# A change to a kernel

A Trainium2 kernel in raw Bass. Each change is traced through the code before it is run; then its result is given, and at the end why.

## The inputs

The reference program's inputs, by name, type and shape:

~~~text
x: float32 [64, 32, 256]
ctx_1024: float32 [64, 257, 256]
mask_BxS2_bf1: bool [64, 257]
L0_xattn_ln_x_g: float32 [256]
L0_xattn_ln_x_b: float32 [256]
L0_xattn_ln_l_g: float32 [256]
L0_xattn_ln_l_b: float32 [256]
L0_xattn_qn_g: float32 [64]
L0_xattn_kn_g: float32 [64]
L0_xattn_Wq: float32 [256, 1024]
L0_xattn_Wkv: float32 [256, 2048]
L0_xattn_Wout: float32 [1024, 256]
L0_xattn_bout: float32 [256]
L0_attn_Wq: float32 [256, 256]
L0_attn_Wk: float32 [256, 256]
L0_attn_Wv: float32 [256, 256]
L0_attn_Wo: float32 [256, 256]
L0_attn_qn_w: float32 [16]
L0_attn_kn_w: float32 [16]
L0_ffn_gate_w: float32 [256, 64]
L0_ffn_shared_gate_w: float32 [256, 1]
L0_ffn_shared_gate_up_w: float32 [256, 1024]
L0_ffn_shared_down_w: float32 [512, 256]
L0_ffn_expert_gate_up_w: float32 [64, 256, 256]
L0_ffn_expert_down_w: float32 [64, 128, 256]
L1_xattn_wq: float32 [256, 16, 64]
L1_xattn_wk: float32 [256, 16, 64]
L1_xattn_wv: float32 [256, 16, 64]
L1_xattn_wo: float32 [16, 64, 256]
L1_xattn_bo: float32 [256]
L1_attn_c_attn_w: float32 [768, 256]
L1_attn_c_attn_b: float32 [768]
L1_attn_q2l_w: float32 [32, 16]
L1_attn_q2l_b: float32 [32]
L1_attn_kv2l_w: float32 [32, 16]
L1_attn_kv2l_b: float32 [32]
L1_attn_l2o_w: float32 [16, 32]
L1_attn_l2o_b: float32 [16]
L1_attn_wqk_w: float32 [32, 32]
L1_attn_wqk_b: float32 [32]
L1_attn_cproj_w: float32 [256, 256]
L1_attn_cproj_b: float32 [256]
L1_ffn_weight: float32 [256, 256]
L1_ffn_aux_weight1: float32 [256, 256]
L1_ffn_aux_weight2: float32 [256, 256]
L1_ffn_bias: float32 [256]
~~~

## The kernel

This version passes the check below. Parts that the changes do not touch are left out, as marked.

~~~python
from collections import namedtuple
from contextlib import ExitStack, contextmanager
import numpy as np
import concourse.bass as bass
from concourse import mybir
F32 = mybir.dt.float32
BF16 = mybir.dt.bfloat16
U32 = mybir.dt.uint32
F32R = mybir.dt.float32r
U8 = mybir.dt.uint8
ALU = mybir.AluOpType
ACT = mybir.ActivationFunctionType
AX = mybir.AxisListType
P = 128
B, S, D = 64, 32, 256
NT = B * S // P
BT = P // S
FC = D // P
H, DH = 16, 64
# ... lines 20 to 27 left out
HC = H // BT
# ... lines 29 to 36 left out
class Kit:
    def __init__(self, nc, ctx, dram):
        self.nc, self.dram, self.used = nc, dram, []
        self.all = ctx.enter_context(nc.psum_tensor("banks", [P, 8, 512], F32))
        self.bank = [self.all[:, 2 * i:2 * i + 2, :] for i in range(4)]
        self.X = ctx.enter_context(nc.sbuf_tensor("residual", [P, NT, D], F32))
        self.ident = ctx.enter_context(nc.sbuf_tensor("ident", [P, P], F32))
# ... lines 44 to 57 left out
    def semaphore(self, name):
        self.used.append(self.nc.alloc_semaphore(name=name))
        return self.used[-1]
    def psum(self, i):
        return self.bank[i // 2][:, i % 2, :]
    def buffers(self, stack, **shapes):
        made = {}
        for name, (shape, dtype) in shapes.items():
            made[name] = stack.enter_context(self.nc.sbuf_tensor(f"{name}_{self.nc.next_id()}", shape, dtype))
        return named(made)
    def sems(self, stage, names):
        return named({n: self.semaphore(f"{stage}_{n}") for n in names.split()})
# ... lines 70 to 76 left out
def row_stats(nc, dve, rows, stats, mean_var, stats_done, aggr_done, base=0):
# ... lines 78 to 88 left out
        self.kit, self.nc = kit, kit.nc
# ... lines 90 to 103 left out
    def ready(self, dve, count=1):
        dve.wait_ge(self.s.rstd, count)
    def rows(self, out, n, rstd=None):
# ... lines 107 to 119 left out
def past(engine, sem, value):
    if not isinstance(value, int) or value > 0:
        engine.wait_ge(sem, value)
class KeyedFront:
    RB, QB, KEYS = 4, 4, 4
    ROWS = KF * P
    TAIL = S + LEFT
    NK = ROWS + TAIL
    def __init__(self, kit, stack, stage, weights):
        self.kit, self.weights = kit, weights
        ROWS, NK = self.ROWS, self.NK
        self.m = kit.buffers(
            stack, q=([P, self.QB, NP_, S], F32), kT=([P, 2, NP_, NK], F32), mask=([P, 2, NK], BF16), one=([P, P], BF16), tails=([P, 2, D], F32R),
            raw=([P, 2, KF, D], F32), stats=([P, KF, 6], F32), mv=([P, 2, KF, 2], F32), rstd=([P, 2, KF], F32), rows=([P, self.RB, KF, D], F32),
# ... lines 134 to 140 left out
    def raw(self, engine, n, j):
# ... lines 142 to 147 left out
    def stack(self, engine, n, j):
        d = self.kit.dram
        for at, rows in ((0, d.lat_hi_b[n]), (S, d.lat_lo_b[n]), (2 * S, d.lat_hi_b[n]), (PARTS * S, d.last_parts[n])):
            engine.dma_start(self.m.tails[at:at + rows.shape[0], j % 2, :].bitcast(F32), rows).then_inc(self.stack_in[j % 2], 16)
def keyed_vector(front, dve):
    kit, nc, m, s, wk = front.kit, front.kit.nc, front.m, front.s, front.weights.mk
    RB, KEYS, ROWS, NK = front.RB, front.KEYS, front.ROWS, front.NK
# ... lines 155 to 180 left out
    def keys(n, k, i, banks=key_bank):
# ... lines 182 to 191 left out
def keyed_pool(front, pool):
    kit, nc, m, s, wk = front.kit, front.kit.nc, front.m, front.s, front.weights.mk
    RB, KEYS, ROWS, NK = front.RB, front.KEYS, front.ROWS, front.NK
# ... lines 195 to 210 left out
def keyed_scalar(front, act):
    kit, nc, m, s, wk = front.kit, front.kit.nc, front.m, front.s, front.weights.mk
    RB, KEYS, ROWS, NK = front.RB, front.KEYS, front.ROWS, front.NK
# ... lines 214 to 237 left out
def keyed_tensor(front, pe):
    kit, nc, m, s, wk = front.kit, front.kit.nc, front.m, front.s, front.weights.mk
    RB, KEYS, ROWS, NK = front.RB, front.KEYS, front.ROWS, front.NK
# ... lines 241 to 250 left out
    def keys(n, k, i, banks=key_bank):
# ... lines 252 to 298 left out
def latent_queries(kit, cross, front, ahead):
    nc, d = kit.nc, kit.dram
    X = kit.X
# ... lines 302 to 306 left out
    with kit.stage() as st:
        m = kit.buffers(
            st, stats=([P, NT + 1, 6], F32), mv=([P, NT, 2], F32), r1=([P, NT], F32), var2=([P, NT], F32), r2=([P, NT], F32), r=([P, NT], F32),
# ... lines 310 to 313 left out
            qT=([P, 2, BT, NP_, S], F32), kT=([P, 2, BT, NP_, S], F32), last=([B, D], F32), mvl=([B, 1, 2], F32), rl=([B, 1], F32),
# ... lines 315 to 317 left out
        s = kit.sems("lat", "w_in wk_in last_in valid_in half set ident16 stats aggr eps r1 r1sq var2 r2 r gain cent ln_ready hi lo lnT_ps lnT k_ps k_sq k_copied kss "
                     "q_ps q_sq q_copied qss rq_scaled rq rk_scaled rk qh kh qT_ps qT_low qT_high kT_ps kT last_cent passed lastn last_hi last3 lastT_ps lastT kl_ps kl_sq "
                     "kl_copied kl_ss rkl_scaled rkl klh klT_ps klT masked mask_out last_out sel_in high split")
        x_in = kit.several("lat", "x_in", XP)
        ln_stored, qT_stored, kT_stored = kit.pair("lat", "ln_stored"), kit.pair("lat", "qT_stored"), kit.pair("lat", "kT_stored")
        def past(engine, sem, value):
            if not isinstance(value, int) or value > 0:
                engine.wait_ge(sem, value)
        with nc.Block(no_gpsimd_drain=True) as block:
# ... lines 327 to 380 left out
            def _(dve):
# ... lines 382 to 426 left out
                def scaled(rows, inverse, done):
                    nc.vector.tensor_tensor(rows.rearrange("p (h e) -> p h e", h=H), rows.rearrange("p (h e) -> p h e", h=H),
                                            inverse.unsqueeze(2).to_broadcast([rows.shape[0], H, DH]), ALU.mult).then_inc(done, 1)
                def queries(n, k):
                    dve.wait_ge(s.rq, n + 1)
                    dve.wait_ge(s.q_copied, n + 1)
                    scaled(m.q[:, k, :], m.rq[:, k, :], s.qh)
# ... lines 434 to 437 left out
                def queries_T(n, k, stores):
                    dve.wait_ge(qT_stored[k], stores * 16)
                    dve.wait_ge(s.qT_ps, n * 2 + 1)
                    nc.vector.tensor_scalar(m.qT[:, k, :, 0:HP, :], kit.psum(6).rearrange("p (a b t) -> p b a t", a=HP, b=BT), m.gain[:, 2:3], None, ALU.mult).then_inc(s.qT_low, 1)
# ... lines 442 to 591 left out
            def _(act):
# ... lines 593 to 614 left out
                def queries_T(n, k, stores):
                    act.wait_ge(qT_stored[k], stores * 16)
                    act.wait_ge(s.qT_ps, n * 2 + 2)
                    nc.scalar.activation(m.qT[:, k, :, HP:NP_, :], kit.psum(7).rearrange("p (a b t) -> p b a t", a=HP, b=BT), ACT.Identity, scale=m.gain[:, 2:3]).then_inc(s.qT_high, 1)
                def keys_T(n, k, stores):
                    act.wait_ge(kT_stored[k], stores * 16)
                    for i, bank in enumerate((1, 6)):
                        act.wait_ge(s.kT_ps, n * 2 + (i + 1))
                        nc.scalar.copy(m.kT[:, k, :, i * HP:(i + 1) * HP, :], kit.psum(bank).rearrange("p (a b t) -> p b a t", a=HP, b=BT)).then_inc(s.kT, 1)
# ... lines 624 to 681 left out
            def _(pe):
# ... lines 683 to 696 left out
                def queries(n, k):
                    pe.wait_ge(s.lnT, n + 1)
                    past(pe, s.q_copied, n)
                    product(m.lnT[:, k], P, 4, m.wq, s.q_ps)
# ... lines 701 to 707 left out
                def queries_T(n, k):
                    pe.wait_ge(s.qh, n + 1)
                    past(pe, s.kT, n * 2)
                    columns(m.q[:, k, 0:HP * P], 6, P, s.qT_ps)
                    past(pe, s.qT_high, n)
                    columns(m.q[:, k, HP * P:INNER], 7, P, s.qT_ps)
                def keys_T(n, k):
                    pe.wait_ge(s.kh, n + 1)
                    columns(m.key[:, k, 0:HP * P], 1, P, s.kT_ps)
                    pe.wait_ge(s.qT_low, n + 1)
                    columns(m.key[:, k, HP * P:INNER], 6, P, s.kT_ps)
# ... lines 719 to 787 left out
class CrossWeights:
    def __init__(self, kit, stack, stage, keyed):
        self.kit, self.keyed = kit, keyed
        self.m = kit.buffers(stack, wv=([P, FC, INNER], F32), wo=([P, NP_, D], F32), bo=([P, D], F32))
        if keyed:
            self.mk = kit.buffers(stack, wk_hi=([P, FC, INNER], F32R), wk_lo=([P, FC, INNER], F32R), sel=([P, 2, P], BF16),
                                  g_x=([P, D], F32), b_x=([P, D], F32), heads=([P, 2, S], F32))
            self.loaded, self.count = kit.semaphore(f"{stage}_loaded"), 16 * 6
        else:
            self.mp = kit.buffers(stack, wkT=([P, NP_, D], F32))
            self.first, self.first_count = kit.semaphore(f"{stage}_first"), 16 * 2
            self.loaded, self.count = kit.semaphore(f"{stage}_loaded"), 16 * 2
# ... lines 800 to 814 left out
def cross_keyed(kit, stage, weights, front, plain, after):
    nc, d = kit.nc, kit.dram
    X, wm, wk = kit.X, weights.m, weights.mk
    RB, QB, KEYS, ROWS, TAIL, NK = front.RB, front.QB, front.KEYS, front.ROWS, front.TAIL, front.NK
# ... lines 819 to 822 left out
    with kit.stage() as st:
        own = kit.buffers(
            st, oT=([P, NP_, GT], F32), mix=([P, FC, H, GT], F32), r_hi=([P, 2, KF, D], F32R), r_lo=([P, 2, KF, D], F32R),
            score=([P, HC, NK], F32), top=([P, HC], F32), ntop=([P, HC], F32), mass=([P, HC], F32), rmass=([P, HC], F32),
# ... lines 827 to 830 left out
        score, prob_bank, mix_bank = [kit.psum(i) for i in range(HC)], [kit.psum(i) for i in range(KF + 1)], [kit.psum(3), kit.psum(4)]
# ... lines 832 to 836 left out
        LAST = NG - 1
# ... lines 838 to 842 left out
        with nc.Block(no_gpsimd_drain=True) as block:
# ... lines 844 to 1040 left out
            def _(pe):
                f = keyed_tensor(front, pe)
                def scores(n, k, j, loads):
# ... lines 1044 to 1049 left out
                    for c in range(HC):
                        at = slice(c * S, c * S + 1)
# ... lines 1052 to 1104 left out
                def tile_heads(t):
                    done = LAST * GB + (t + 1) * (GB // 2)
# ... lines 1107 to 1168 left out
def cross_plain(kit, stage, kept, weights, plain, norm, turning, after):
    nc, d = kit.nc, kit.dram
    X, wm, wkT = kit.X, weights.m, weights.mp.wkT
    RB, TB = 4, 4
    HALF = HC // 2
    GN = GT // P
    with kit.memory() as st:
        with ExitStack() as before:
            rotary = RotaryProducts(kit, before, turning)
        m = kit.buffers(
            st, mix=([P, FC, H, GT], F32), qT=([P, NP_, GT], F32), qk=([P, FC, GB, H, S], F32),
# ... lines 1180 to 1190 left out
        score, spread = kit.bank[0:2], kit.bank[2]
        ALL = range(GN)
        def turn(g):
# ... lines 1194 to 1198 left out
        def past(engine, sem, value):
            if value > 0:
                engine.wait_ge(sem, value)
# ... lines 1202 to 1206 left out
        with nc.Block(no_gpsimd_drain=True) as block:
# ... lines 1208 to 1226 left out
            def _(dve):
# ... lines 1228 to 1247 left out
                def queries_T(u, i, tiles):
                    dve.wait_ge(s.q_ps, u * 4 + i)
                    nc.vector.tensor_scalar(m.qT[:, 2 * i - 2:2 * i, span(tiles)], kit.psum(7).rearrange("p (a t) -> p a t", a=2)[:, :, span(tiles)],
                                            DH ** -0.5, None, ALU.mult).then_inc(s.q_dve, 1)
# ... lines 1252 to 1265 left out
                def queries(g):
                    for i in range(1, H, 2):
                        dve.wait_ge(s.qk_ps, g * H + (i + 1))
                        nc.vector.tensor_copy(m.qk[:, :, :, i, :], kit.psum(i % 6).rearrange("p (f b q) -> p f b q", f=FC, b=GB)).then_inc(s.qk_dve, 1)
# ... lines 1270 to 1328 left out
            def _(pool):
# ... lines 1330 to 1339 left out
                def bias(g):
# ... lines 1341 to 1393 left out
            def _(act):
# ... lines 1395 to 1397 left out
                def queries_T(u, i, tiles):
                    act.wait_ge(s.q_ps, u * 4 + i)
                    nc.scalar.mul(m.qT[:, 2 * i - 2:2 * i, span(tiles)], kit.psum(6).rearrange("p (a t) -> p a t", a=2)[:, :, span(tiles)], DH ** -0.5).then_inc(s.q_act, 1)
# ... lines 1401 to 1413 left out
                def mixed(n, j):
                    for f, done in enumerate((s.mix0, s.mix1)):
                        act.wait_ge(s.mix_ps, n * FC + (f + 1))
                        nc.scalar.activation(m.mix[:, f, :, j * S:(j + 1) * S], kit.bank[3][:, f, :].rearrange("p (h q) -> p h q", h=H), ACT.Identity,
                                             bias=m.rowsT[:, n % TB, f, CTX - 1:CTX]).then_inc(done, 1)
                def queries(g):
                    for i in range(0, H, 2):
                        act.wait_ge(s.qk_ps, g * H + (i + 1))
                        nc.scalar.copy(m.qk[:, :, :, i, :], kit.psum(i % 6).rearrange("p (f b q) -> p f b q", f=FC, b=GB)).then_inc(s.qk_act, 1)
# ... lines 1423 to 1462 left out
            def _(pe):
# ... lines 1464 to 1472 left out
                def queries_T(u, i, tiles, n):
                    pe.wait_ge(s.xlT, u + 1)
                    past(pe, (s.mix0, s.mix1)[(i - 1) % 2], n)
                    if i > 2:
                        pe.wait_ge((s.q_act, s.q_dve)[(i - 1) % 2], u * 2 + 1)
                    elif i == 2:
                        past(pe, s.q_dve, u * 2)
                    for pr in (2 * i - 2, 2 * i - 1):
                        for f in range(FC):
                            mm = nc.tensor.matmul(kit.psum(7 - i % 2)[:, pr % 2 * GT + tiles.start * P:pr % 2 * GT + tiles.stop * P], plain.queries[:, f, pr * P:(pr + 1) * P],
                                                  m.xlT[:, f, span(tiles)], start=(f == 0), stop=(f == FC - 1), skip_group_check=True)
                    mm.then_inc(s.q_ps, 1)
# ... lines 1485 to 1517 left out
                def queries(g):
                    for pr in range(NP_):
                        if pr % 2 == 0:
                            pe.wait_ge((s.q_act, s.q_dve)[pr // 2 % 2], turn(g) * 2 + pr // 4 + 1)
                        for i in (2 * pr, 2 * pr + 1):
                            if i >= 6:
                                pe.wait_ge(s.qk_dve if i % 2 else s.qk_act, g * (H // 2) + (i // 2 - 2))
                            elif i >= 4:
                                past(pe, s.p_lo, (g * GB - 2) * KF + i - 3)
                            else:
                                past(pe, s.p, g * (GB * HC) + (i + 1 - HC))
                        for f in range(FC):
                            for half in range(2):
                                at = slice(half * DH, (half + 1) * DH)
                                mm = nc.tensor.matmul(kit.psum((2 * pr + half) % 6)[:, f * GT:(f + 1) * GT], wkT[at, pr, f * P:(f + 1) * P], m.qT[at, pr, :],
                                                      start=True, stop=True)
                                if f == FC - 1:
                                    mm.then_inc(s.qk_ps, 1)
                    pe.wait_ge(s.qk_act, (g + 1) * (H // 2))
                    pe.wait_ge(s.qk_dve, (g + 1) * (H // 2))
# ... lines 1538 to 1557 left out
                def step(g, j, n, inside, more):
                    if inside:
# ... lines 1560 to 1562 left out
                        if more and j == 6:
                            queries_T(turn(g + 1), 1, ALL, n)
                            queries_T(turn(g + 1), 2, ALL, n)
# ... lines 1566 to 1569 left out
                        if more and j == 5:
                            pe.wait_ge(s.xlT, turn(g + 1) + 1)
                        if more and j == 6:
                            pe.wait_ge(s.q_act, turn(g + 1) * 2 + 1)
                            pe.wait_ge(s.q_dve, turn(g + 1) * 2 + 1)
                        mix(n)
                    elif more:
                        queries_T(turn(g + 1), 3, ALL, n)
                        queries_T(turn(g + 1), 4, ALL, n)
                        queries(g + 1)
# ... lines 1580 to 1589 left out
                for tile in ALL:
                    rows_T(0, range(tile, tile + 1), 0)
                    for i in range(1, 5):
                        queries_T(tile, i, range(tile, tile + 1), 0)
                pe.wait_ge(rotary.s.ready, 3)
                pe.wait_ge(weights.first, weights.first_count)
                queries(0)
                scores(0, 0)
                scores(0, 1)
                pe.wait_ge(weights.loaded, weights.count)
                groups(step, project)
class PlainWeights:
# ... lines 1602 to 1612 stand in the diff
        m, d = self.m, self.kit.dram
        for i, w in enumerate((d.WqT, d.WkT0, d.WvT)):
            engine.dma_start(m.w[:, :, i * D:(i + 1) * D], w.rearrange("(f p) n -> p f n", p=P)).then_inc(self.loaded, 16)
# ... lines 1616 to 1622 stand in the diff
    rotary = True
    def __init__(self, kit, stack):
        self.kit = kit
        self.m = kit.buffers(
            stack, wo=([P, FC, D], F32), bo=([P, D], F32), cos=([P, 16], F32), sin=([P, 2, 16], F32), causal=([P, S], F32), wqk=([P, P], F32), wqkb=([P, 1], F32),
            w=([P, FC, QKV], F32), b=([P, QKV], BF16))
        self.zeroed, self.loaded, self.count = kit.semaphore("rotary_zeroed"), kit.semaphore("rotary_loaded"), 16 * (5 + 8)
    def zero(self, pool):
        self.kit.nc.gpsimd.memset(self.m.wqk[:], 0.0).then_inc(self.zeroed, 1)
        self.kit.nc.gpsimd.memset(self.m.b[:], 0.0).then_inc(self.zeroed, 1)
    def load(self, engine):
# ... lines 1634 to 1637 left out
        engine.wait_ge(self.zeroed, 2)
        for j in range(4):
            engine.dma_start(m.wqk[32 * j:32 * j + 32, 32 * j:32 * j + 32], d.wqkT).then_inc(self.loaded, 16)
            engine.dma_start(m.wqkb[32 * j:32 * j + 32, :], d.wqkb.unsqueeze(1)).then_inc(self.loaded, 16)
class RotaryProducts:
    def __init__(self, kit, stack, weights):
        self.kit, self.out = kit, weights
        self.m = kit.buffers(
            stack, cw=([P, 6, D], F32), cb=([P, 6], F32), rep=([P, 2, 32], F32), bd=([P, 2, 8, 32], F32), blk=([P, P], F32),
            kvr=([32, 8, 16], F32), lor=([32, 8, 16], F32), kvb=([32, 1], F32), qlb=([P, 32], F32), klb=([P, 32], F32), lob=([P, 16], F32),
            cbb=([P, 6, P], F32), bdv=([P, P], F32), kvbb=([32, P], F32), b=([P, QKV], F32), rest=([P, QKV], F32), high=([P, QKV], BF16), mid=([P, QKV], BF16))
        self.count = 16 * 11
        self.s = kit.sems("rotary_w", "loaded m2_ps bd bdv cbb out_ps out0 out1 ready high rest mid parts")
    def load(self, engine):
        m, d, s = self.m, self.kit.dram, self.s
        for src, dst in ((d.kvb.unsqueeze(1), m.kvb[:]), (d.kv2l.unsqueeze(1).to_broadcast([32, 8, 16]), m.kvr[:]), (d.l2oT.unsqueeze(1).to_broadcast([32, 8, 16]), m.lor[:]),
                         (d.blk, m.blk[:]), (d.cw.rearrange("(c p) n -> p c n", p=P), m.cw[:])):
            engine.dma_start(dst, src).then_inc(s.loaded, 16)
        for i, src in enumerate((d.q2lT, d.kv2lT)):
            engine.dma_start(m.rep[:, i], src.unsqueeze(0).to_broadcast([8, 16, 32])).then_inc(s.loaded, 16)
        for src, dst in ((d.cb, m.cb[:]), (d.q2lb.partition_broadcast(P), m.qlb[:]), (d.kvb.partition_broadcast(P), m.klb[:]), (d.l2ob.partition_broadcast(P), m.lob[:])):
            engine.dma_start(dst, src).then_inc(s.loaded, 16)
    def take(self, dve):
        nc, kit, m, s, w = self.kit.nc, self.kit, self.m, self.s, self.out.m.w
        dve.wait_ge(s.loaded, self.count)
        for i in range(2):
            nc.vector.tensor_tensor(m.bd[:, i], m.rep[:, i].unsqueeze(1).to_broadcast([P, 8, 32]), m.blk[:].rearrange("p (j e) -> p j e", e=16)[:, :, 0:1].to_broadcast([P, 8, 32]), ALU.mult).then_inc(s.bd, 1)
# ... lines 1665 to 1673 left out
        nc, kit, s, w = self.kit.nc, self.kit, self.s, self.out.m.w
# ... lines 1675 to 1679 left out
        nc, kit, m, s = self.kit.nc, self.kit, self.m, self.s
# ... lines 1681 to 1687 left out
    def high(self, act):
        nc, m, s, bias = self.kit.nc, self.m, self.s, self.out.m.b
# ... lines 1690 to 1698 left out
    def mid(self, act):
        nc, m, s, bias = self.kit.nc, self.m, self.s, self.out.m.b
        act.wait_ge(s.rest, 1)
        nc.scalar.copy(m.mid[:], m.rest[:]).then_inc(s.mid, 1)
        nc.scalar.copy(bias[32:33, :], m.rest[32:33, :]).then_inc(s.parts, 1)
    def low(self, dve):
        nc, m, s, bias = self.kit.nc, self.m, self.s, self.out.m.b
        dve.wait_ge(s.mid, 1)
        dve.wait_ge(s.rest, 1)
        dve.wait_ge(self.out.zeroed, 2)
        nc.vector.tensor_tensor(bias[64:65, :], m.rest[64:65, :], m.mid[64:65, :], ALU.subtract).then_inc(s.parts, 1)
    def products(self, pe):
        nc, kit, m, s = self.kit.nc, self.kit, self.m, self.s
# ... lines 1712 to 1733 left out
def self_attention(kit, stage, weights, norm, ahead, extra, after):
    nc = kit.nc
    X = kit.X
    rotary, wm = weights.rotary, weights.m
    LS = S ** -0.5
# ... lines 1739 to 1759 stand in the diff
            return h % BT * HC + h // BT
        def past(engine, sem, value):
            if value > 0:
                engine.wait_ge(sem, value)
        def steps(step):
            for n in range(-6, NT + 1):
                step(n, lambda i: 0 <= n + i < NT)
        with nc.Block(no_gpsimd_drain=True) as block:
# ... lines 1768 to 1771 left out
            def _(dve):
                norm.ready(dve, NG - 1)
                def rows(n):
                    past(dve, s.xlT_ps, n - 1)
                    norm.rows(m.xl[:, n % 2, :], n).then_inc(s.xl, 1)
                def key_sums(n):
                    dve.wait_ge(s.sq, n + 1)
# ... lines 1779 to 1805 stand in the diff
                    dve.wait_ge(s.top, n + 1)
                    past(dve, s.p, n)
                    nc.vector.tensor_tensor(m.score[:].rearrange("p (a c) k -> p a c k", a=BT), score,
                                            m.top[:].rearrange("p (a c) -> p a c", a=BT).unsqueeze(3).to_broadcast([P, BT, HC, S]), ALU.subtract).then_inc(s.shift, 1)
                def softmax(n):
# ... lines 1811 to 1815 left out
                    nc.vector.tensor_tensor(m.prob[:], m.prob[:], m.rmass[:].unsqueeze(2).to_broadcast([P, H, S]), ALU.mult).then_inc(s.prob, 1)
# ... lines 1817 to 1826 left out
                def step(n, has):
                    if n == -4:
                        constants()
                    if has(1):
                        shifted(n + 1)
                    if has(-1):
                        add(n - 1)
                    if has(1):
                        softmax(n + 1)
                    if has(6):
                        if n + 6 == NT - GN:
                            norm.ready(dve, NG)
# ... lines 1839 to 1844 stand in the diff
                        else:
                            key_sums(n + 4)
                    if n == -2:
                        for t in range(NT - GN, NT):
                            norm.tile(dve, t)
                def constants():
                    dve.wait_ge(weights.loaded, weights.count)
                    if rotary:
# ... lines 1853 to 1859 stand in the diff
                def inner(n):
                    if rotary:
                        pool.wait_ge(s.lat, n * 2 + 2)
                        past(pool, s.qk, n)
                        lat, turn = (x[:].rearrange("p h (i e) -> p h i e", e=2) for x in (r.lat, r.turn))
                        for e in range(2):
                            nc.gpsimd.tensor_tensor(turn[:, :, :, e], lat[:, :, :, 1 - e], wm.sin[:, e, :].unsqueeze(1).to_broadcast([P, 2 * H, 16]), ALU.mult).then_inc(s.turned, 1)
                    else:
                        pool.wait_ge(s.ss, n + 1)
                        past(pool, s.qk, n - 1)
                        inv_root(nc, pool, kit.neg_half[:, 0:2 * H], r.rss[:, n % 2, :], r.ss[:], 1.0 / 16, float(np.finfo(np.float32).eps), ALU.add, s.scaled, n + 1, s.rss)
                def bias(n):
                    pool.wait_ge(s.xl, n + 1)
                    nc.gpsimd.tensor_tensor(X[:, n, :], X[:, n, :], wm.bo[:], ALU.add).then_inc(s.biased, 1)
                def step(n, has):
                    if rotary and has(2):
                        bias(n + 2)
                    if has(4):
                        inner(n + 4)
                    if n == 0:
                        norm.root(pool, NT - GN, GN, NG - 1)
                    if has(-2) and n % GN == 1:
                        after.root(pool, n - 3, GN, (n - 3) // GN)
                if rotary:
                    nc.gpsimd.memset(r.one[:], 1.0).then_inc(s.one, 1)
# ... lines 1885 to 1895 stand in the diff
                def rows_T(n):
                    act.wait_ge(s.xlT_ps, n + 1)
                    past(act, s.qk_ps, (n - 1) * (2 if rotary else 1))
                    nc.scalar.copy(m.xlT[:, n % 2].rearrange("p f t -> p (f t)"), kit.psum(0)[:, 0:D]).then_inc(s.xlT, 1)
                def inner(n):
                    if rotary:
                        past(act, s.turned, n * 2)
                        for i in range(2):
                            act.wait_ge(s.qk_ps, n * 2 + i + 1)
                            if i == 1:
                                act.wait_ge(s.cosed, n * 2 + 1)
                            nc.scalar.copy(r.lat[:, i * H:(i + 1) * H, :], kit.psum(2 + i).rearrange("p (h l) -> p h l", h=H)).then_inc(s.lat, 1)
                    else:
                        act.wait_ge(s.qk_ps, n + 1)
                        past(act, s.ss, n)
                        nc.scalar.activation(r.sq[:], kit.psum(2), ACT.Square).then_inc(s.sq, 1)
                        past(act, s.qk, n - 1)
                        nc.scalar.copy(r.raw[:, n % 2], kit.psum(2)).then_inc(s.raw, 1)
# ... lines 1914 to 1944 stand in the diff
                    nc.scalar.activation(m.prob[:].rearrange("p h k -> p (h k)"), m.score[:].rearrange("p h k -> p (h k)"), ACT.Exp).then_inc(s.p, 1)
                def mix_T(n):
                    act.wait_ge(s.y_ps, n + 1)
# ... lines 1948 to 1965 stand in the diff
                    if extra is not None and n == -4:
                        extra.first_copy(act)
                    if extra is not None and n == -3:
                        extra.second_copy(act)
                steps(step)
            @block.tensor
            def _(pe):
                def rows_T(n):
                    pe.wait_ge(s.xl, n + 1)
                    past(pe, s.xlT, n)
                    for f in range(FC):
                        mm = nc.tensor.transpose(kit.psum(0)[:, f * P:(f + 1) * P], m.xl[:, n % 2, f * P:(f + 1) * P], kit.ident[:])
                    mm.then_inc(s.xlT_ps, 1)
                def product(out, n, columns, bias):
                    if rotary:
                        nc.tensor.matmul(out, r.one[:], wm.b[:, columns], start=True, stop=False)
                    for f in range(FC):
                        mm = nc.tensor.matmul(out, m.xlT[:, n % 2, f, :], w[:, f, columns], start=(f == 0 and not rotary), stop=(f == FC - 1))
                    return mm
                def values(n):
                    pe.wait_ge(s.xlT, n + 1)
                    past(pe, s.x_add, n - 4)
                    past(pe, s.v, n * 2)
# ... lines 1989 to 2023 stand in the diff
                            pe.wait_ge(s.masked, 1)
# ... lines 2025 to 2034 stand in the diff
                    pe.wait_ge(s.pT, n + 1)
                    if more:
                        pe.wait_ge(s.shift, n + 2)
                    for f in range(FC):
                        for i in range(2):
                            for a in range(BT):
                                for b in range(BT):
                                    rows, part, h = slice(b * S, (b + 1) * S), slice(a * S, (a + 1) * S), f * 2 * BT + 2 * a + i
                                    mm = nc.tensor.matmul(mixed[part, b, f, :], m.v[rows, n % VB, h, :], m.pT[rows, n % 2, place(h), :],
                                                          start=(i == 0), stop=(i == 1), skip_group_check=True)
                    mm.then_inc(s.y_ps, 1)
                def output(n):
                    pe.wait_ge(s.yT, n + 1)
                    pe.wait_ge(s.v, min(n + 5, NT) * 2)
                    past(pe, s.x_add, n)
                    for f in range(FC):
                        mm = nc.tensor.matmul(kit.psum(1)[:, 0:D], m.yT[:, f, :], wm.wo[:, f, :], start=(f == 0), stop=(f == FC - 1))
                    mm.then_inc(s.o_ps, 1)
# ... lines 2053 to 2060 stand in the diff
                        output(n - 1)
# ... lines 2062 to 2068 stand in the diff
                    if extra is not None and n == -4:
                        extra.first_product(pe)
                    if extra is not None and n == -3:
                        extra.second_product(pe)
                if rotary:
                    pe.wait_ge(s.one, 1)
                pe.wait_ge(weights.loaded, weights.count)
                steps(step)
class MapWeights:
    def __init__(self, kit, stack):
        self.kit = kit
        self.m = kit.buffers(stack, wT=([P, FC, D], F32), a1T=([P, FC, D], F32), a2=([P, FC, D], F32), b=([P, D], F32), a12=([P, FC, D], F32), w=([P, FC, D], F32))
        self.loaded, self.count = kit.semaphore("map_loaded"), 64
        self.a12_ps, self.a12, self.w_ps, self.w = (kit.semaphore(f"map_{n}") for n in ("a12_ps", "a12", "w_ps", "w"))
        self.bank = [kit.psum(6), kit.psum(7)]
# ... lines 2084 to 2088 left out
    def product(self, lhsT, rhs, bank, done):
# ... lines 2090 to 2092 left out
        mm.then_inc(done, 1)
# ... lines 2094 to 2105 left out
def tanh_map(kit, weights, norm):
    nc, d = kit.nc, kit.dram
    X = kit.X
    TB, AHEAD = 4, 3
    with kit.memory() as st:
        wm = weights.m
# ... lines 2112 to 2114 left out
        def past(engine, sem, value):
            if value > 0:
                engine.wait_ge(sem, value)
# ... lines 2118 to 2181 left out
E_, TOPK, CAP = 64, 8, 128
I_, IS = 128, 512
# ... lines 2184 to 2186 left out
class MixtureWeights:
    def __init__(self, kit, stack):
        self.kit = kit
        self.m = kit.buffers(stack, wg=([P, FC, E_ + 1], F32), sgu=([P, FC, 2 * IS], F32), sd=([P, IS // P, D], F32), before=([P, P], F32),
                             rank=([P, NT], F32), first=([P, E_], F32), anti=([P, P], F32))
        self.loaded, self.count = kit.semaphore("moe_loaded"), 112
# ... lines 2193 to 2198 left out
class ExpertWeights:
    def __init__(self, kit, stack):
        self.kit = kit
        m = kit.buffers(stack, wgu=([P, E_ // 2, FC, 2 * I_], F32), wd=([I_, E_ // 2, D], F32))
        self.wgu, self.wd = m
        self.loaded, self.count = kit.semaphore("experts_early"), 2 * 16 * (E_ // 2)
# ... lines 2205 to 2210 left out
        self.kit = kit
        self.m = kit.buffers(stack, flat=([P, EB * ROUTED], F32))
        self.rows = self.m.flat[:].rearrange("p (b c) -> p b c", b=EB)
# ... lines 2214 to 2223 left out
def route(kit, weights, norm, kept, early, routed):
    nc, d = kit.nc, kit.dram
    X = kit.X
    GN, GT_, ROUNDS = NT // 4, 4, CAP // 8
    HALF = GN // 2
# ... lines 2229 to 2231 left out
    with kit.stage() as st:
        wm = weights.m
        m = kit.buffers(
            st, ones=([P, P], BF16), before=([P, P], BF16), xlT=([P, FC, B * S], F32), logit=([P, NT, E_ + 1], F32), best=([P, NT, TOPK], F32),
            rest=([P, GT_, E_], F32), chosen=([P, NT, E_], BF16), keep=([P, GT_, E_], F32), place=([P, GT_, E_], F32), far=([P, E_], F32), spot=([P, GT_, TOPK], F32),
            key=([P, HALF, GT_, E_], F32), far_key=([P, HALF, GT_, 2, E_], F32), keyT=([P, HALF * GT_ * P], F32), order=([P, CAP], F32), orderT=([CAP, P], F32), token=([CAP, E_], F32),
# ... lines 2238 to 2243 left out
        with nc.Block(no_gpsimd_drain=True) as block:
# ... lines 2245 to 2257 left out
            def _(dve):
# ... lines 2259 to 2280 left out
                def put(g):
# ... lines 2282 to 2295 left out
                    key = m.key[:, g] if g < HALF else m.far_key[:, g - HALF, :, 1, :]
# ... lines 2297 to 2402 left out
            def _(act):
# ... lines 2404 to 2407 left out
                def keys_T(g):
                    use, part = RING["keys", g], slice(DH * (g // HALF), DH * (g // HALF) + E_)
                    act.wait_ge(s.ring_ps, use + 1)
                    nc.scalar.copy(m.keyT[part, (g % HALF) * GS:(g % HALF + 1) * GS], kit.psum(use % 2)[part, :]).then_inc(s.ring, 1)
# ... lines 2412 to 2450 left out
            def _(pe):
# ... lines 2452 to 2487 left out
                def keys_T(g):
                    use = RING["keys", g]
                    pe.wait_ge(s.key, g + 1)
                    pe.wait_ge(s.ring, use - 1)
                    for i in range(GT_):
                        if g < HALF:
                            mm = nc.tensor.transpose(kit.psum(use % 2)[0:E_, i * P:(i + 1) * P], m.key[:, g, i, :], kit.ident[:])
                        else:
                            mm = nc.tensor.transpose(kit.psum(use % 2)[:, i * P:(i + 1) * P], m.far_key[:, g - HALF, i].rearrange("p h e -> p (h e)"), kit.ident[:])
                    mm.then_inc(s.ring_ps, 1)
# ... lines 2498 to 2562 left out
def experts(kit, kept, weights, routed, plain):
    nc, d = kit.nc, kit.dram
    TURN = E_ // 2
    with kit.memory() as st:
        m = kit.buffers(
            st, rowsT=([P, 2, FC, CAP], F32), silu=([I_, 2, CAP], F32), hidT=([I_, 2, CAP], F32),
            out=([CAP, OB, D], F32), zero=([2, D], F32))
        s = kit.sems("exp", "zero zero_out rT_ps rT gu_ps silu hid y_ps out")
        rows, rows_in, stored = routed.rows, routed.rows_in, kit.several("exp", "stored", OB)
# ... lines 2572 to 2672 left out
        kit = Kit(nc, ctx, dram)
# ... lines 2674 to 2696 left out
def kernel(**inputs):
# ... lines 2698 to 2733 left out
    for i in ("hi", "lo"):
        lat = nc.dram_tensor(f"scratch_lat_{i}", (B * S, D), F32, kind="Internal").ap()
# ... lines 2736 to 2748 left out
~~~

## The check

Each version is built for the chip and then run in the instruction-level simulator with its race detector on. The run must end, and the outputs must be finite and agree with the reference within bounds. A version can fail by a data race, a semaphore race, a deadlock, NaN or inf, wrong values, a read of memory that it has not written, or a refusal by the build. The simulator fills memory that was never written with NaN and refuses most reads of bytes that still belong to an earlier tile.

## Change 1, to the kernel above

~~~diff
--- before.py
+++ after.py
@@ -1602,11 +1602,11 @@
     rotary = False
     def __init__(self, kit, stack, later, queries_in):
         self.kit, self.flat = kit, kit.buffers(later, flat=([P, FC * 4 * D], F32)).flat
-        gain = kit.buffers(stack, gain=([P, 2], F32)).gain
+        gain = kit.buffers(stack, gain=([P, 2, 2], F32)).gain
         cut = FC * 3 * D
         self.m = named({"w": self.flat[:, 0:cut].rearrange("p (f n) -> p f n", f=FC), "wo": self.flat[:, cut:].rearrange("p (f n) -> p f n", f=FC), "gain": gain})
         self.queries, self.queries_in = self.flat[:].rearrange("p (f n) -> p f n", f=FC), queries_in
-        self.zeroed, self.loaded, self.count = kit.semaphore("plain_zeroed"), kit.semaphore("plain_loaded"), 16 * (4 + 2 * BT)
+        self.zeroed, self.loaded, self.count = kit.semaphore("plain_zeroed"), kit.semaphore("plain_loaded"), 16 * (4 + 4 * BT)
     def zero(self, pool):
         self.kit.nc.gpsimd.memset(self.m.gain[:], 0.0).then_inc(self.zeroed, 1)
     def load(self, engine):
@@ -1616,7 +1616,9 @@
         engine.dma_start(m.wo[:], d.WoT.rearrange("(f p) n -> p f n", p=P)).then_inc(self.loaded, 16)
         for j in range(BT):
             for i, g in enumerate((d.qn_w, d.kn_w)):
-                engine.dma_start(m.gain[j * S:j * S + 16, i:i + 1], g.unsqueeze(1)).then_inc(self.loaded, 16)
+                for half in range(2):
+                    at = j * S + half * 16
+                    engine.dma_start(m.gain[at:at + 16, i, half:half + 1], g.unsqueeze(1)).then_inc(self.loaded, 16)
     def load_queries(self, engine):
         engine.dma_start(self.queries, self.kit.dram.wq1.rearrange("(f p) n -> p f n", p=P)).then_inc(self.queries_in, 16)
 class RotaryWeights:
@@ -1739,21 +1741,21 @@
     EV = D // H
     VB = 5
     QK = 1024 if rotary else 512
+    WIDTH, PARTS_Q = (2 * H * S, 1) if rotary else (2 * H * 16, 2)
     GN = GT // P
     with kit.stage() as st:
         m = kit.buffers(
-            st, xl=([P, 2, D], F32), xlT=([P, 2, FC, P], F32), qk=([P, 2, 2 * H, S], F32), v=([P, VB, H, S], F32), qT=([P, 2, HC, P], F32), kT=([P, 2, HC, P], F32),
+            st, xl=([P, 2, D], F32), xlT=([P, 2, FC, P], F32), qk=([P, 2, WIDTH], F32), v=([P, VB, H, S], F32), qkT=([P, 2, WIDTH], F32), qT=([P, 2, H * S], F32),
             score=([P, H, S], F32), top=([P, H], F32), prob=([P, H, S], F32), mass=([P, H], F32), rmass=([P, H], F32), pT=([P, 2, H, S], F32), yT=([P, FC, P], F32))
         if rotary:
             r = kit.buffers(st, one=([P, P], BF16), causal=([P, HC, S], BF16),
-                            lat=([P, 2 * H, S], F32), turn=([P, 2 * H, S], F32), qrT=([P, 512], F32), qb=([P, 1], F32))
+                            lat=([P, 2 * H, S], F32), turn=([P, 2 * H, S], F32), qb=([P, 1], F32))
             w = wm.w
         else:
-            r = kit.buffers(st, raw=([P, 2, 512], F32), sq=([P, 512], F32), ss=([P, 2 * H], F32), rss=([P, 2, 2 * H], F32), gain=([P, 1], F32))
+            r = kit.buffers(st, raw=([P, 2, 512], F32), sq=([P, 512], F32), ss=([P, 2 * H], F32), rss=([P, 2, 2 * H], F32), gain=([P, 2], F32))
             w = wm.w
-        s = kit.sems(stage, "zero one masked gain qb xl xlT_ps xlT qk_ps v_ps sq raw v ss scaled rss lat cosed turned qk qT_ps kT_ps qrT qrT_ps qT kT s_ps "
+        s = kit.sems(stage, "zero one masked gain qb xl xlT_ps xlT qk_ps v_ps sq raw v ss scaled rss lat cosed turned qk qkT qrT_ps qT s_ps "
                      "top shift p mass rmass prob pT y_ps yT o_ps biased x_add passed")
-        first_v, first_qk, all_v, all_qk = (1, 0, 2, 0) if rotary else (1, 2, 3, 4)
         score = kit.all[:, 4:8, 0:P].rearrange("p a (c k) -> p a c k", c=HC)
         mixed = kit.all[:, 4:8, P:P + FC * S].rearrange("p b (f q) -> p b f q", f=FC)
         def place(h):
@@ -1779,27 +1781,29 @@
                     past(dve, s.rss, n)
                     nc.vector.tensor_reduce(r.ss[:], r.sq[:].rearrange("p (h e) -> p h e", e=16), AX.X, ALU.add).then_inc(s.ss, 1)
                 def cosines(n):
-                    past(dve, s.kT_ps, n - 1)
+                    past(dve, s.qkT, n - 1)
                     for done, i in ((0, 1), (1, 0)):
                         dve.wait_ge(s.qk_ps, n * 2 + i + 1)
                         if done:
                             dve.wait_ge(s.lat, n * 2 + 1)
-                        nc.vector.tensor_tensor(m.qk[:, n % 2, i * H:(i + 1) * H, :].rearrange("p h (i e) -> p h i e", e=2),
+                        nc.vector.tensor_tensor(m.qk[:, n % 2, i * H * S:(i + 1) * H * S].rearrange("p (h i e) -> p h i e", h=H, e=2),
                                                 kit.psum(2 + i).rearrange("p (h i e) -> p h i e", h=H, e=2),
                                                 wm.cos[:].unsqueeze(1).unsqueeze(3).to_broadcast([P, H, 16, 2]), ALU.mult).then_inc(s.cosed, 1)
                 def queries_keys(n):
                     if rotary:
                         dve.wait_ge(s.cosed, n * 2 + 2)
                         dve.wait_ge(s.turned, n * 2 + 2)
-                        nc.vector.tensor_tensor(m.qk[:, n % 2], m.qk[:, n % 2], r.turn[:], ALU.add).then_inc(s.qk, 1)
+                        nc.vector.tensor_tensor(m.qk[:, n % 2], m.qk[:, n % 2], r.turn[:].rearrange("p h l -> p (h l)"), ALU.add).then_inc(s.qk, 1)
                     else:
-                        if n < 2:
-                            dve.wait_ge(s.zero, (first_qk, all_qk)[n])
                         dve.wait_ge(s.raw, n + 1)
                         dve.wait_ge(s.rss, n + 1)
-                        past(dve, s.kT_ps, n - 1)
-                        nc.vector.tensor_tensor(m.qk[:, n % 2, :, 0:16], r.raw[:, n % 2].rearrange("p (h e) -> p h e", e=16),
+                        past(dve, s.qkT, n - 1)
+                        nc.vector.tensor_tensor(m.qk[:, n % 2].rearrange("p (h e) -> p h e", e=16), r.raw[:, n % 2].rearrange("p (h e) -> p h e", e=16),
                                                 r.rss[:, n % 2].unsqueeze(2).to_broadcast([P, 2 * H, 16]), ALU.mult).then_inc(s.qk, 1)
+                def queries_keys_T(n):
+                    dve.wait_ge(s.qk, n + 1)
+                    past(dve, s.s_ps, n - 1)
+                    nc.vector.transpose(m.qkT[:, n % 2], m.qk[:, n % 2]).then_inc(s.qkT, 1)
                 def shifted(n):
                     dve.wait_ge(s.s_ps, n + 1)
                     nc.vector.tensor_reduce(m.top[:].rearrange("p (a c) -> p a c", a=BT), score, AX.X, ALU.max).then_inc(s.top, 1)
@@ -1839,6 +1843,7 @@
                         rows(n + 6)
                     if has(3):
                         queries_keys(n + 3)
+                        queries_keys_T(n + 3)
                     if has(4):
                         if rotary:
                             cosines(n + 4)
@@ -1853,7 +1858,7 @@
                         nc.vector.tensor_scalar(r.qb[:], wm.wqkb[:], LS, None, ALU.mult).then_inc(s.qb, 1)
                         nc.vector.tensor_copy(r.causal[:], wm.causal[:].unsqueeze(1).to_broadcast([P, HC, S])).then_inc(s.masked, 1)
                     else:
-                        nc.vector.scalar_tensor_tensor(r.gain[:], wm.gain[:, 0:1], 16 ** -0.5, wm.gain[:, 1:2], ALU.mult, ALU.mult).then_inc(s.gain, 1)
+                        nc.vector.scalar_tensor_tensor(r.gain[:], wm.gain[:, 0], 16 ** -0.5, wm.gain[:, 1], ALU.mult, ALU.mult).then_inc(s.gain, 1)
                 steps(step)
             @block.gpsimd
             def _(pool):
@@ -1885,11 +1890,7 @@
                     pool.wait_ge(weights.loaded, weights.count)
                 pool.wait_ge(s.xl, 2)
                 nc.gpsimd.memset(m.v[:, 0], 0.0).then_inc(s.zero, 1)
-                if not rotary:
-                    nc.gpsimd.memset(m.qk[:, 0], 0.0).then_inc(s.zero, 1)
                 nc.gpsimd.memset(m.v[:, 1:VB], 0.0).then_inc(s.zero, 1)
-                if not rotary:
-                    nc.gpsimd.memset(m.qk[:, 1], 0.0).then_inc(s.zero, 1)
                 steps(step)
             @block.scalar
             def _(act):
@@ -1914,31 +1915,23 @@
                 def values(n):
                     act.wait_ge(s.v_ps, n + 1)
                     if n < 2:
-                        act.wait_ge(s.zero, (first_v, all_v)[n])
+                        act.wait_ge(s.zero, n + 1)
                     past(act, s.y_ps, n - VB + 1)
                     src = kit.psum(1)[:, D:2 * D].rearrange("p (a i e) -> p a i e", i=2, e=EV)
                     dst = m.v[:, n % VB].rearrange("p (a i) l -> p a i l", i=2)
                     for i in range(2):
                         nc.scalar.copy(dst[:, :, i, i * EV:(i + 1) * EV], src[:, :, i, :]).then_inc(s.v, 1)
-                def queries_T(n):
-                    act.wait_ge(s.qT_ps, n + 1)
+                def queries(n):
+                    if n == 0:
+                        act.wait_ge(s.qb if rotary else s.gain, 1)
+                    past(act, s.s_ps, n - 1)
                     if rotary:
-                        past(act, s.qrT_ps, n)
-                        nc.scalar.copy(r.qrT[:], kit.psum(2)).then_inc(s.qrT, 1)
+                        act.wait_ge(s.qrT_ps, n + 1)
+                        nc.scalar.activation(m.qT[:, n % 2], kit.psum(2), ACT.Identity, bias=r.qb[:], scale=LS).then_inc(s.qT, 1)
                     else:
-                        act.wait_ge(s.gain, 1)
-                        past(act, s.s_ps, n - 1)
-                        nc.scalar.activation(m.qT[:, n % 2].rearrange("p c t -> p (c t)"), kit.psum(2), ACT.Identity, scale=r.gain[:]).then_inc(s.qT, 1)
-                def keys_T(n):
-                    act.wait_ge(s.kT_ps, n + 1)
-                    past(act, s.s_ps, n - 1)
-                    nc.scalar.copy(m.kT[:, n % 2].rearrange("p c t -> p (c t)"), kit.psum(3)).then_inc(s.kT, 1)
-                def latent_T(n):
-                    act.wait_ge(s.qrT_ps, n + 1)
-                    if n == 0:
-                        act.wait_ge(s.qb, 1)
-                    past(act, s.s_ps, n - 1)
-                    nc.scalar.activation(m.qT[:, n % 2].rearrange("p c t -> p (c t)"), kit.psum(2), ACT.Identity, bias=r.qb[:], scale=LS).then_inc(s.qT, 1)
+                        act.wait_ge(s.qkT, n + 1)
+                        for half in range(2):
+                            nc.scalar.activation(m.qT[:, n % 2, half * D:(half + 1) * D], m.qkT[:, n % 2, 0:D], ACT.Identity, scale=r.gain[:, half:half + 1]).then_inc(s.qT, 1)
                 def exps(n):
                     act.wait_ge(s.shift, n + 1)
                     past(act, s.pT, n)
@@ -1948,18 +1941,16 @@
                     past(act, s.o_ps, n)
                     nc.scalar.copy(m.yT[:].rearrange("p f (b q) -> p b f q", b=BT), mixed).then_inc(s.yT, 1)
                 def step(n, has):
-                    if has(2):
-                        queries_T(n + 2)
+                    if not rotary and has(2):
+                        queries(n + 2)
                     if has(1):
                         exps(n + 1)
-                    if has(2):
-                        keys_T(n + 2)
                     if has(5):
                         rows_T(n + 5)
                     if has(0):
                         mix_T(n)
                     if rotary and has(2):
-                        latent_T(n + 2)
+                        queries(n + 2)
                     if has(4):
                         values(n + 4)
                         inner(n + 4)
@@ -1989,35 +1980,31 @@
                     product(kit.psum(1)[:, D:2 * D], n, slice(QK, QK + D), rotary).then_inc(s.v_ps, 1)
                 def project(n):
                     pe.wait_ge(s.xlT, n + 1)
-                    past(pe, s.qT, n - 1)
-                    past(pe, s.kT, n - 1)
                     if rotary:
+                        past(pe, s.qT, n - 1)
                         past(pe, s.lat, n * 2)
                         past(pe, s.cosed, n * 2)
                     else:
                         past(pe, s.raw, n)
                     for i in range(QK // 512):
                         product(kit.psum(2 + i), n, slice(i * 512, (i + 1) * 512), rotary).then_inc(s.qk_ps, 1)
-                def queries_keys_T(n, more):
-                    pe.wait_ge(s.qk, n + 1)
+                def latent_T(n, more):
+                    pe.wait_ge(s.qkT, n + 1)
                     if more:
-                        if rotary:
-                            pe.wait_ge(s.lat, n * 2 + 4)
-                            pe.wait_ge(s.cosed, n * 2 + 4)
-                        else:
-                            pe.wait_ge(s.raw, n + 2)
-                    for i, done in enumerate((s.qT_ps, s.kT_ps)):
-                        for c in range(HC):
-                            mm = nc.tensor.transpose(kit.psum(2 + i)[:, c * P:(c + 1) * P], m.qk[:, n % 2, (i * HC + c) * BT:(i * HC + c + 1) * BT, :].rearrange("p h l -> p (h l)"), kit.ident[:])
-                        mm.then_inc(done, 1)
-                def latent_T(n):
-                    pe.wait_ge(s.qrT, n + 1)
-                    nc.tensor.matmul(kit.psum(2), wm.wqk[:], r.qrT[:], start=True, stop=True).then_inc(s.qrT_ps, 1)
+                        pe.wait_ge(s.lat, n * 2 + 4)
+                        pe.wait_ge(s.cosed, n * 2 + 4)
+                    nc.tensor.matmul(kit.psum(2), wm.wqk[:], m.qkT[:, n % 2, 0:H * S], start=True, stop=True).then_inc(s.qrT_ps, 1)
+                def query(h):
+                    at = h * S if rotary else h % 2 * D + h // 2 * S
+                    return slice(at, at + S)
+                def key(h):
+                    at = H * S + h * S if rotary else D + h // 2 * S
+                    return slice(at, at + S)
                 def scores(n):
                     if n == 0 and extra is not None:
                         pe.wait_ge(extra.w, 1)
-                    pe.wait_ge(s.qT, n + 1)
-                    pe.wait_ge(s.kT, n + 1)
+                    pe.wait_ge(s.qT, (n + 1) * PARTS_Q)
+                    pe.wait_ge(s.qkT, n + 1)
                     past(pe, s.yT, n - 1)
                     if rotary:
                         if n == 0:
@@ -2025,10 +2012,11 @@
                         for a in range(BT):
                             nc.tensor.matmul(kit.all[:, 4 + a, 0:P], kit.ident16[:], r.causal[:].rearrange("p c k -> p (c k)"), start=True, stop=False, skip_group_check=True)
                     for c in range(HC):
-                        for b in range(BT):
-                            for a in range(BT):
-                                rows, tokens = slice(a * S, (a + 1) * S), slice(b * S, (b + 1) * S)
-                                mm = nc.tensor.matmul(score[tokens, a, c, :], m.qT[rows, n % 2, c, tokens], m.kT[rows, n % 2, c, tokens],
+                        for i in range(BT):
+                            for b in range(BT):
+                                a, tokens = (i + b) % BT, slice(b * S, (b + 1) * S)
+                                h = c * BT + a
+                                mm = nc.tensor.matmul(score[tokens, a, c, :], m.qT[tokens, n % 2, query(h)], m.qkT[tokens, n % 2, key(h)],
                                                       start=not rotary, stop=True, skip_group_check=True)
                     mm.then_inc(s.s_ps, 1)
                 def mix(n, more):
@@ -2053,8 +2041,6 @@
                 def step(n, has):
                     if has(1):
                         scores(n + 1)
-                    if has(2):
-                        queries_keys_T(n + 2, has(3))
                     if has(5):
                         rows_T(n + 5)
                     if has(-1):
@@ -2062,7 +2048,7 @@
                     if has(0):
                         mix(n, has(1))
                     if rotary and has(2):
-                        latent_T(n + 2)
+                        latent_T(n + 2, has(3))
                     if has(4):
                         values(n + 4)
                         project(n + 4)
~~~

### Trace

1. The hunks, in order.
- PlainWeights: `gain` becomes [P, 2, 2]; `count` becomes 16·(4 + 4·BT); the gain DMAs go to `[at:at + 16, i, half]`.
- Buffers: `qk` and new `qkT` are [P, 2, WIDTH], `qT` is [P, 2, H·S], `kT` and `qrT` go, `r.gain` is [P, 2]; semaphore `qkT` replaces `qT_ps kT_ps qrT kT`.
- DVE: `cosines` and `queries_keys` wait on `qkT`; new `queries_keys_T` is a `nc.vector.transpose`; new slices in `constants`.
- Pool: the `m.qk` memsets go.
- ACT: `values` waits `zero >= n + 1`; `queries` replaces three functions; step order changes.
- PE: `project` loses the `kT` wait; `latent_T` reads `m.qkT` into bank 2; `query`, `key`; new score operands and loop order.

2. Counts. BT = 4, HC = 4, NT = 16. Plain loads: 3 + 1 + 4·2·2 = 20 DMAs, and 16·(4 + 16) = 320 agrees. `s.zero` gets two increments: the first covers `m.v[:, 0]`, the second slots 1 to 4, so `values(0)` waits 1 and `values(1)` waits 2. `s.qT` gets one increment per tile when rotary and two when plain, matching `(n + 1) * PARTS_Q`.

3. Space. Rotary WIDTH = 1024, plain 512. Rotary before: `qk` 8192 B, `qT` 4096, `kT` 4096, `qrT` 2048, total 18432. After: 8192 + 8192 + 4096 = 20480, a growth of 2 KiB. Plain: 16384 before, 4096·3 = 12288 after. The stage total cannot be formed from the printed lines.

4. The DVE transpose. The Trainium skill, "VectorE: DVE Perf Modes", states that it transposes 32×32 blocks independently, SBUF to SBUF. Input [128, WIDTH], both dimensions multiples of 32. So `qkT[b·32 + l, j·32 + t] = qk[b·32 + t, j·32 + l]`: batch b stays on quadrant b. Every column of `qk` is written first: rotary by two `cosines` halves of 512, plain by one product over 32·16 = 512 columns, so the removed memsets are not needed.

5. Layout, rotary. Block j = head h for j < 16, key head at H·S + h·S. `wqk` holds the same `wqkT` in four diagonal blocks and `wqkb` is repeated four times, so it acts on batch quadrants as it did on head quadrants. `kit.psum(2)` [128, 512] gets column h·32 + t, and `query(h)` = h·S matches. The head mapping h = c·BT + a equals the old chunk `(i * HC + c) * BT` with row block a.

6. Layout, plain. Block j < 8 holds query heads 2j (rows 0–15) and 2j+1 (rows 16–31); keys start at column 256 = D. `gain[.., i, half]` is nonzero only on rows `half * 16` to +16 of each quadrant, the rest zero from `zero`. `r.gain[:, half]` masks one half. For h = 5: `query` = 256 + 64, `key` = 256 + 64; rows 0–15 of the query are zero, rows 16–31 meet key head 5. The product is right, and `qT` columns 0–511 are all written.

7. SBUF hazards on `qkT[n % 2]`. The writer waits `qk >= n + 1` and `s_ps >= n - 1`, so scores(n−2) finished. Is the ACT read in plain `queries(n-2)` covered? scores(n−2) waited `qT >= 2(n-1)`, which those reads increment. Is `latent_T(n-2)` covered? Its `qrT_ps` precedes `queries(n-2)`, whose `qT` precedes scores(n−2). `qk[n % 2]` rewriting waits `qkT >= n - 1`; rotary `queries_keys` follows `cosed`. `qT[n % 2]` rewriting waits `s_ps >= n - 1`. Scores wait both `qT` and `qkT`.

8. Bank 2, rotary. `latent_T(n)` writes after `lat` and `cosed` reach 2n + 4, the reads of project(n+1). For n = 15, `more` is false, but `qkT >= 16` implies `cosed >= 32` and `turned >= 32`, the latter after `lat >= 32`. The read by `queries(n-1)`: in PE step n−2, scores(n−1) comes first with `qT >= n`. For n = 0 there is no earlier read. project(n+2) follows with `past(pe, s.qT, n + 1)`, which covers `queries(n)`. Bank 3 is now written only by project, guarded by `lat` and `cosed` at 2n.

9. Bank 2, plain. Only project writes it, after `raw >= n`; the `raw` copy follows the Square on ACT as before. The dropped `qT` wait guarded transposes that no longer exist.

10. Deadlock. DVE step n−3 transposes tile n, waiting scores(n−2), issued first in PE step n−3. That needs `queries(n-2)` from ACT step n−4 and `yT >= n - 3` from `mix_T(n-4)`, also step n−4. PE step k `latent_T(k+2)` needs `qkT >= k + 3` from DVE step k−1, and `cosed >= 2k + 8` from `cosines(k+3)` at DVE step k−1, which waits `qkT >= k + 2` from step k−2. project(k+4) waits ACT step k `queries(k+2)`, which needs only the preceding `latent_T`. For k = −2: `latent_T(0)` needs DVE step −3, where `past(s_ps, -1)` is skipped. No cycle appears.

11. Score matmuls and PSUM banks. Output `score[tokens, a, c, :]` is bank 4 + a, quadrant b; operands sit on partitions 32b to 32b+31, so the tile is row b, column b. The Trainium skill, "PSUM — Partial Sum Buffer", warns that different row tiles writing one bank × quadrant collide, and that row tiles should not use one bank at the same time. Each (bank, quadrant b) is written only by row tile b. Does a bank get two row tiles in turn? i = 0: banks 4, 5, 6, 7 for b = 0..3; i = 1: banks 5, 6, 7, 4. Bank 5 is written by row tile 1, then three matmuls later by row tile 0 on another quadrant. The same page reports different quadrants of a bank as independent for engine pairs and measured the row-tile error only within one quadrant. Whether the simulator tracks row tiles by whole bank is not stated. In the rotary case the full-row causal matmul precedes these on the same banks, as it did before the change with 32-row matmuls accumulating after it.

12. Accumulation. Plain: `start=True` clears bits only, each 32×32 region is written once. Rotary: the causal matmul sets columns 0–127 on all quadrants, and each score adds once. Every (a, b, c) is visited once as i runs 0 to 3.

13. Legality. The `constants` inputs `wm.gain[:, 0]`, `wm.gain[:, 1]` are [128, 2], both from partition 0. The ACT scale is a [128, 1] fp32 pointer. Stationary and moving operands share start partition 32b, including 96. `latent_T` has N = 512, one bank.

14. Weighing. Counts, layouts, waits and writers agree, and no wait cycle appears. The open points are row tiles sharing a bank across quadrants in step 11, a possible bank conflict, and the 2 KiB rotary growth. The riskiest new access is the transpose into `m.qkT[:, n % 2]`, closed by `past(dve, s.s_ps, n - 1)`. The forecast is a pass, with the bank conflict the likeliest failure otherwise.

Verdict before the run: it passes the check (chance of passing: 57 in 100).

### Result

The version failed with a data race.

~~~text
PsumBankConflict: PSUM bank conflict (core 0): DVE READ(banks) and the earlier PE WRITE(banks) both use PSUM bank 4, partitions 0-31, and nothing orders them: the earlier instruction is PE instruction #8281 and engine DVE is only synchronized with PE instructions through #8226.
Prior Instruction I-24249 :  PE Matmult out=[dt.float32@banks_set+2144:[[4096, 32], [1, 32]]] in=[dt.float32@qkT_23023_set+960:[[1024, 32], [1, 32]], dt.float32@qT_23024_set+704:[[1024, 32], [1, 32]]] start_tensor_calc=True stop_tensor_calc=True tile_size=(32, 32) tile_position=(0, 0) 
Current Instruction I-23091 : DVE TensorReduce wait:S[sa0_s_ps]>=1 out=[dt.float32@top_23026_set:[[16, 128], [1, 16]]] in=[dt.float32@banks_set+2048:[[4096, 128], [512, 4], [32, 4], [1, 32]]] op=AluOpType.max axis=AxisListType.X  update:S[sa0_top]++1
~~~

## Trying a fix

The current instruction is `shifted(0)`: its `TensorReduce` waits `s_ps>=1` and reads bank 4. The PE write has row pitch 1024, so it is the plain stage: `qkT` offset 960 = 512 + 256 + 6·32, `qT` 704 = 512 + 6·32, head 12 in slot 1, hence `scores(1)`. From #8226, the end of `scores(0)`, six matmuls and transposes and then 48 score matmuls precede #8281. Nothing makes `scores(1)` wait for `shifted(0)`. Before, `kT >= 2` did: `keys_T(1)` followed `exps(0)`, which waits `shift >= 1`. Now plain `queries(1)` precedes `exps(0)`. Later tiles are covered by the `shift` wait in `mix`, rotary ones by `queries` after `exps`. The repair must supply `shift >= n` before the writes; a wait in `scores` leaves the ACT order alone.

~~~diff
--- before.py
+++ after.py
@@ -2005,4 +2005,5 @@
                         pe.wait_ge(extra.w, 1)
                     pe.wait_ge(s.qT, (n + 1) * PARTS_Q)
+                    past(pe, s.shift, n)
                     pe.wait_ge(s.qkT, n + 1)
                     past(pe, s.yT, n - 1)
~~~

`shift` counts n only after both reads of the score banks in `shifted(n - 1)`, so `scores(n)` can no longer overwrite them. The new wait closes no cycle: `shifted(n - 1)` needs `scores(n - 1)`, one PE step earlier, and `exps(n - 2)`. No buffer or count changes. The remaining risk is a second fault in later steps or in the rotary stage, or wrong values, which the early stop would have hidden; a pass is likelier. Chance of passing: 85 in 100.

The patched version passed the check.

The run confirms the missing wait and shows no second fault in the simulator; the patched version was not run on a chip. The patch cures the fault. Its wait binds only for `scores(1)` in the plain stage; elsewhere `mix`, or `queries` behind `exps` when rotary, already gives that order. It gives up only the overlap of `scores(1)` with `shifted(0)`, which was the fault, and no part of the change. No other printed place needs the same wait. One phrase above is loose: 1024 is the row pitch of the matmul's operands, while its output has 4096. Of the operands' pitches only that of `qkT` tells the plain stage, since `qT` has 1024 in both stages.

## Why change 1 failed

The rule that decides the case comes from the message and agrees with the Trainium skill, "PSUM — Partial Sum Buffer": two engines on one bank and quadrant must be ordered. Before the change `kT >= 2` carried that order on the first trip, waited for in `project(3)` and again in `scores(1)`. A chip is exposed too, when DVE lags: a collision error, or tile 1's scores read as tile 0's (not run).

The trace in hindsight. No step traced score banks 4 to 7 between PE and DVE. Step 11 visited them only for PE against PE, and step 7 closed with "Scores wait both `qT` and `qkT`", which covers the operands, not the output. Step 1 noted that "`project` loses the `kT` wait" and missed that `scores` loses it as well; what that wait carried through `exps` was never listed. Running PE steps −1 and 0 would have shown no `mix` between `scores(0)` and `scores(1)`. Step 14's claim that the waits agree is therefore false.

Two smaller statements leave something out, without bearing on this failure. Step 11's "Each (bank, quadrant b) is written only by row tile b" holds for the scores alone: `mix` writes bank 4 + b, quadrant a, from row tile b, and the `shift`, `pT` and `yT` waits keep it apart from the scores. Step 10's "needs only the preceding `latent_T`" leaves out `past(act, s.s_ps, n - 1)` in `queries`, which an earlier PE step satisfies.

The bank conflict named as fallback was a different one, row tiles sharing a bank across quadrants. The patched version keeps that loop order; its pass settles nothing about the chip.

To carry over. When a wait is removed or its semaphore moves to another engine, list what the old incrementing instruction had waited for earlier in its queue, and recheck the consumer's output banks against their previous readers. Do this on the first pipeline trips too, where guards under `has(...)` and `past(...)` are skipped.
